# A change to a kernel

A Trainium2 kernel in raw Bass. Each change is traced through the code before it is run; then its result is given, and at the end why.

## The kernel

This version passes the check below. Parts that the changes do not touch are left out, as marked.

~~~python
import concourse.bass as bass
from concourse import mybir
from contextlib import ExitStack
def cond_seq_program(nc, x, expert1_col, expert1_row, expert2_col, expert2_row, angles, l1_w, l1_vec,
                     dom_w, rows, ln_rows, const_f, tokmask, params, param_at, out):
    f32, bf16, i32 = mybir.dt.float32, mybir.dt.bfloat16, mybir.dt.int32
    ALU, ACT, AX = mybir.AluOpType, mybir.ActivationFunctionType, mybir.AxisListType
    B, S, D = x.shape
    E1 = l1_w.shape[2]
    IC = l1_w.shape[3] // D
    A = param_at["down_wt"][2]
    E2 = dom_w.shape[0]
    R = param_at["gate_w1t"][2]
    Q = 4
    W = (B + E1 * (Q - 1)) // Q
    NSLOT = W * Q
    WP = -(-W // 4) * 4
    NP = 128
    SC = 8
    NX = S // SC
    PS = 3
    NPERM = (S + PS - 1) // PS
    NK = 4
    NY = 4
    GPQ = 4
    NQ = B * S // (NP * GPQ)
    TQ = NP * GPQ
    TWO_PI_HI, TWO_PI_LO = 6.28125, 0.0019353071795864769
    MAGIC = float(3 * 2 ** 22)
    EPS1, EPS2, EPS3 = 1e-12, 1e-5, 1e-8
    KNOB = min(max(1.0, 0.1), 1.0)
# ... lines 32 to 37 left out
    with ctx:
        def sb(name, shape, dt=f32):
            return ctx.enter_context(nc.sbuf_tensor(name, shape, dt))
        def sem(name):
            return ctx.enter_context(nc.semaphore(name))
        cst = sb("cst", [NP, c_n])
        def const(name, p=NP):
            a, b = c_at[name]
            return cst[0:p, a:b]
# ... lines 47 to 50 left out
        def param(name):
            p, a, n = param_at[name]
            return prm[0:p, a:a + n]
# ... lines 54 to 56 left out
        gw1, gb1, gw2, gb2, rwt = (param(n) for n in ("gate_w1t", "gate_b1", "gate_w2", "gate_b2", "resp_wt"))
        xb = sb("xb", [B, S, D])
        xr = sb("xr", [B, S, D])
        xT = sb("xT", [D, W, S, Q])
        bank = sb("bank", [D, 2, E1, IC * D])
        vec = sb("vec", [NP, E1, 2, D])
        oh16 = sb("oh16", [E1, WP], bf16)
        bo_rest, bo3 = sb("bo_rest", [E1, 2, D]), sb("bo3", [E1, 3, D], bf16)
        wi_st = sb("wi_st", [D, 2, IC * D])
        e1c_i, e2c_i = sb("e1c_i", [B, 1], i32), sb("e2c_i", [B, 1], i32)
        e1r_i, e2r_i = sb("e1r_i", [E1, B], i32), sb("e2r_i", [E2, B], i32)
        e1c, e1r, e2r = sb("e1c", [B, 1]), sb("e1r", [E1, B]), sb("e2r", [E2, B])
        e2f, e2g_i = sb("e2f", [B, 1]), sb("e2g_i", [B, 1], i32)
        oh1 = sb("oh1", [B, E1])
        oh1r = sb("oh1r", [E1, B])
        oh2r = sb("oh2r", [E2, B])
        cnt = sb("cnt", [E1, 4])
        start4 = sb("start4", [E1, 1])
        ohw = sb("ohw", [E1, 2, WP])
        rank = sb("rank", [B, 8])
        placed = sb("placed", [B, NSLOT])
        place = sb("place", [B, NSLOT])
        row_i = sb("row_i", [NP, W], i32)
        ew_i = sb("ew_i", [1, WP], i32)
        ang = sb("ang", [B, 12])
        biW = sb("biW", [D, IC, W])
        hT = sb("hT", [D, 2, IC * NP])
        bst, mv = sb("bst", [NP, 6]), sb("mv", [NP, 2, 2])
        ve, rstd = sb("ve", [NP, 2]), sb("rstd", [NP, 2])
        yg = sb("yg", [NP, D])
        y1 = sb("y1", [NP, NY, D])
        mhalf = sb("mhalf", [NP, GPQ])
        phalf = sb("phalf", [NP, 1])
        Z, Zp, Zs = sb("Z", [2 * A, 2 * A]), sb("Zp", [2 * A, 2 * A]), sb("Zs", [2 * A, 2 * A])
        gsv = sb("gsv", [2 * A, 8])
        dG = sb("dG", [B, A * A])
        dW = sb("dW", [NP, B // Q, Q, A])
        biasT = sb("biasT", [NP, B // Q])
        x1k = xb[:, :, :].rearrange("p s d -> p (s d)").rearrange("p (i n) -> p i n", i=NQ)
        x1T = sb("x1T", [D, 2, TQ])
        hid = sb("hid", [NP, 2, GPQ * S])
        eobd = sb("eobd", [NP, GPQ, Q, S])
        r2 = sb("r2", [NP, 2, TQ])
        bst2, mv2 = sb("bst2", [NP, GPQ, 6]), sb("mv2", [NP, 2, GPQ, 2])
        ln2s = sb("ln2s", [NP, 2, 4, GPQ])
        y2 = sb("y2", [NP, 2, TQ])
        lnr = sb("lnr", [NP, 2, D])
        x2T = sb("x2T", [D, 2, TQ])
        x2k = sb("x2k", [NP, NK, TQ])
        tt_s = sb("tt_s", [A, 2, A])
        uo_t, ur, vo = sb("uo_t", [A, D]), sb("ur", [A, A]), sb("vo", [D, A])
        vv, p1, fm = sb("vv", [A, A]), sb("p1", [A, D]), sb("fm", [A, D])
        M = sb("M", [D, D])
        rrow = sb("rrow", [1, 8, D])
        rsp = sb("rsp", [1, 2, 3, D], bf16)
        rb3, ones3 = sb("rb3", [3, 2, D], bf16), sb("ones3", [3, NP], bf16)
        hb2 = sb("hb2", [NP, 1])
        junk = sb("junk", [NP, 1])
        saf = sb("saf", [NP, 2, B // Q])
        pooled = sb("pooled", [D, 2, GPQ * Q])
        h1 = sb("h1", [R, 2, GPQ * Q])
        stg = sb("stg", [NP, 3, GPQ])
        stt_ = sb("stt_", [NP, 2, GPQ])
        oS = sb("oS", [NP, 2, GPQ, D])
        bk = [ctx.enter_context(nc.psum_tensor(f"bank{i}", [128, 512], f32)) for i in range(8)]
        names = """ld_const ld_ids ld_ang ld_mask ld_prm ld_wi ld_wo ld_vec ld_rows ld_ids2 ids_f oh1_done oh1r_done oh2r_done
            cnt_done wcount_a wcount_done start_mm start_done end_done ohw_a ohw_done rank_mm rank_done
            base_mm base_done place_done placed_done pl_mm pl_done ew_mm ew_done row_mm row_done bi_mm bi_done
            ang_a ang_b ang_c ang_d ang_e trig_done nst_done rot_a rot_done perm_mm perm_act perm_dve
            wi_staged mm1_done gelu_done mm2_done oh16_done bst_done mv_done ve_done rstd_done yg_done y1_done
            half_done junk_done gram_mm z_done piv_done zs_done gpow_done t0_done gadd_done grec_done t_done
            diag_done dpow_done dadd_done drec_done ts_done post_pe post_cp e2f_a e2f_done e2g_done
            dG_done dwd_done dW_zero dW_done bias_mm bias_done eobd_zero xp_done x1T_done down_done hid_done
            eo_mm eobd_done up_done r2_done bst2_done mv2_done ve2_done rstd2_done nmean2_done
            nmr2_done y2_done y2T_done x2T_done pool_done x2k_a x2k_done z_done3 h1_mm h1_done st_mm
            tanh_done sig_done st_done o_done out_done rrow_a rsp_a rsp_b rsp_c rsp_d rsp_done
            rb3_done hb2_done saf_a saf_done""".split()
        s = {n: sem(n) for n in names + [f"ld_x{k}" for k in range(NX)]
             + [f"ld_x1_{k}" for k in range(NQ)] + [f"y1_stored_{k}" for k in range(NY)]}
        def after(eng, name, n):
            if not isinstance(n, int) or n > 0:
                eng.wait_ge(s[name], n)
        def ld(eng, dst, src, name):
            eng.dma_start(dst, src).then_inc(s[name], 16)
        x1_dram = nc.dram_tensor("layer1_out", ((B + NSLOT) * S, D), f32, kind="Internal").ap()
        dw_dram = nc.dram_tensor("dw_by_batch", (B, A * A), f32, kind="Internal").ap()
        block = ctx.enter_context(nc.Block())
        H = [[bk[0], bk[1]], [bk[2], bk[3]]]
        OT = [bk[4], bk[5], bk[6]]
        Z3 = [bk[3], bk[5]]
        def expert_regs(eng, name):
            regs = [[eng.alloc_register(f"{name}{k}{j}") for j in range(4)] for k in range(2)]
            def load(w):
                if w % 4 == 0:
                    eng.load(regs[w // 4 % 2], ew_i[0:1, w:w + 4])
            def at(w):
                return eng.snap(regs[w // 4 % 2][w % 4], min_val=0, max_val=E1 - 1)
            return load, at
        SLOTS = W + 4
        POST = A + 1
        def load_x1(eng, first):
            for k in range(NY):
                eng.wait_ge(s[f"y1_stored_{k}"], 16 * len(range(k, W, NY)))
            for i in range(first, NQ, 2):
                ld(eng, x1k[:, i, :].rearrange("p (g d) -> p g d", g=GPQ),
                   x1_dram[TQ * i:TQ * (i + 1)].rearrange("(g p) d -> p g d", p=NP), f"ld_x1_{i}")
        @block.sync
        def _(sp):
            ld(sp, e1c_i[:, :], expert1_col, "ld_ids")
            ld(sp, ang[:, 0:2], angles, "ld_ang")
            for k in range(NX):
                ld(sp, xb[:, k * SC:(k + 1) * SC, :], x[:, k * SC:(k + 1) * SC, :], f"ld_x{k}")
            ld(sp, prm[:, :], params, "ld_prm")
            ld(sp, bank[:, 0, :, :], l1_w[:, 0], "ld_wi")
            ld(sp, bank[:, 1, :, :], l1_w[:, 1], "ld_wo")
            ld(sp, vec[:, :, :, :], l1_vec.partition_broadcast(NP), "ld_vec")
            ld(sp, e2c_i[:, :], expert2_col, "ld_ids2")
            ld(sp, e2r_i[:, :], expert2_row.partition_broadcast(E2), "ld_ids2")
            sp.wait_ge(s["dG_done"], 16)
            ld(sp, dw_dram, dG[:, :], "dwd_done")
            sp.wait_ge(s["dwd_done"], 16)
            sp.wait_ge(s["dW_zero"], 1)
            for q in range(Q):
                ld(sp, dW[A * q:A * q + A, :, q, :],
                   dw_dram.rearrange("(g q) (a o) -> q a g o", q=Q, a=A)[q], "dW_done")
            sp.wait_ge(s["rsp_done"], 3)
            for k in range(2):
                for j in range(3):
                    ld(sp, rb3[j:j + 1, k, :], rsp[0:1, k, j, :], "rb3_done")
            load_x1(sp, 0)
            for i in range(NQ):
                sp.wait_ge(s["o_done"], i + 1)
                after(sp, "out_done", 16 * i)
                sp.dma_start(out[Q * GPQ * i:Q * GPQ * (i + 1)].rearrange("(g q) s d -> (q s) g d", q=Q),
                             oS[:, i % 2, :, :]).then_inc(s["out_done"], 16)
            sp.wait_ge(s["out_done"], 16 * NQ)
        @block.gpsimd
        def _(pool):
            pool.memset(mhalf[:, :], -0.5)
            pool.memset(phalf[:, :], 0.5)
            pool.memset(ones3[:, :], 1.0).then_inc(s["half_done"], 1)
            pool.memset(eobd[:, :, :, :], 0.0).then_inc(s["eobd_zero"], 1)
            pool.memset(dW[:, :, :, :], 0.0).then_inc(s["dW_zero"], 1)
            pool.wait_ge(s["half_done"], 1)
            pool.wait_ge(s["row_done"], 1)
            for w in range(SLOTS):
                if w < A:
                    pool.wait_ge(s["piv_done"], w + 1)
                    pool.tensor_tensor(gsv[:, 0:1], Zp[:, w:w + 1], phalf[0:2 * A, :], ALU.pow)\
                        .then_inc(s["gpow_done"], 1)
                v = w - 3
                if 0 <= v < W:
                    pool.wait_ge(s["y1_done"], v + 1)
                    pool.indirect_dma_start(x1_dram, bass.IndirectOffsetOnAxis(row_i[:, v:v + 1], 0),
                                            y1[:, v % NY, :], None).then_inc(s[f"y1_stored_{v % NY}"], 16)
                v = w - 2
                if 0 <= v < W:
                    p = v % 2
                    pool.wait_ge(s["ve_done"], v + 1)
                    after(pool, "y1_done", v - 1)
                    pool.tensor_tensor(rstd[:, p:p + 1], ve[:, p:p + 1], mhalf[:, 0:1], ALU.pow)\
                        .then_inc(s["rstd_done"], 1)
                if w == 2:
                    pool.wait_ge(s["e2g_done"], 1)
                    pool.indirect_dma_start(dG[:, :], None, dom_w,
                                            bass.IndirectOffsetOnAxis(e2g_i[:, 0:1], 0)).then_inc(s["dG_done"], 16)
                if w == POST - 1:
                    pool.wait_ge(s["diag_done"], 1)
                    pool.tensor_tensor(gsv[:, 6:7], gsv[:, 5:6], phalf[0:2 * A, :], ALU.pow).then_inc(s["dpow_done"], 1)
            g2 = lnr[:, 0, :].rearrange("p (o d) -> p o d", o=1).broadcast_to([NP, GPQ, D])
            b2 = lnr[:, 1, :].rearrange("p (o d) -> p o d", o=1).broadcast_to([NP, GPQ, D])
            pool.wait_ge(s["ld_rows"], 16 * 2)
            for i in range(NQ + 1):
                if i < NQ:
                    p = i % 2
                    pool.wait_ge(s["mv2_done"], i + 1)
                    after(pool, "y2_done", i - 1)
                    pool.tensor_scalar(ln2s[:, p, 0, :], mv2[:, p, :, 1], EPS2, None, ALU.add).then_inc(s["ve2_done"], 1)
                    pool.tensor_scalar(ln2s[:, p, 2, :], mv2[:, p, :, 0], -1.0, None, ALU.mult).then_inc(s["nmean2_done"], 1)
                    pool.wait_ge(s["ve2_done"], i + 1)
                    pool.tensor_tensor(ln2s[:, p, 1, :], ln2s[:, p, 0, :], mhalf[:, :], ALU.pow).then_inc(s["rstd2_done"], 1)
                    pool.wait_ge(s["nmean2_done"], i + 1)
                    pool.wait_ge(s["rstd2_done"], i + 1)
                    pool.tensor_tensor(ln2s[:, p, 3, :], ln2s[:, p, 2, :], ln2s[:, p, 1, :], ALU.mult).then_inc(s["nmr2_done"], 1)
                if i >= 1:
                    k, p = i - 1, (i - 1) % 2
                    pool.wait_ge(s["y2_done"], k + 1)
                    after(pool, "o_done", k - NK + 1)
                    v = x2k[:, k % NK, :].rearrange("p (g d) -> p g d", g=GPQ)
                    pool.tensor_tensor(v, y2[:, p, :].rearrange("p (g d) -> p g d", g=GPQ), g2, ALU.mult).then_inc(s["x2k_a"], 1)
                    pool.wait_ge(s["x2k_a"], k + 1)
                    pool.tensor_tensor(v, v, b2, ALU.add).then_inc(s["x2k_done"], 1)
        quad = xr[:, :, :].rearrange("b s (k r) -> b s k r", r=4)
        quad_in = xb[:, :, :].rearrange("b s (k r) -> b s k r", r=4)
        @block.scalar
        def _(act):
# ... lines 253 to 271 left out
            def stage(w):
                act_load(w)
                e = act_expert(w)
                after(act, "mm1_done", 2 * (w - 1))
                act.activation(wi_st[:, w % 2, :], bank[:, 0, bass.ds(e, 1), :].rearrange("p o n -> p (o n)"), ACT.Copy)\
                   .then_inc(s["wi_staged"], 1)
# ... lines 278 to 289 left out
            def copies(n):
                act.wait_ge(s["post_pe"], n)
                for dst, src in (((tt_s[:, :, :].rearrange("k m r -> k (m r)"), bk[7][0:A, 0:2 * A]),),
                                 ((uo_t[:, :], bk[7][0:A, 0:D]), (ur[:, :], bk[7][0:A, D:D + A]),
                                  (vo[:, :], bk[7][:, D + A:D + 2 * A])),
                                 ((vv[:, :], bk[7][0:A, 0:A]), (p1[:, :], bk[7][0:A, A:A + D])),
                                 ((fm[:, :], bk[7][0:A, 0:D]),),
                                 ((M[:, :], bk[7][:, 0:D]),))[n - 1]:
                    last = act.activation(dst, src, ACT.Copy)
                last.then_inc(s["post_cp"], 1)
# ... lines 300 to 317 left out
            def gate_h1(k):
                act.wait_ge(s["h1_mm"], k + 1)
                after(act, "st_mm", k - 1)
                act.activation(h1[:, k % 2, :], bk[7][0:R, 0:GPQ * Q], ACT.Relu, bias=gb1[:, :],
                               scale=1.0 / S).then_inc(s["h1_done"], 1)
            def gate_tanh(k):
                act.wait_ge(s["st_mm"], k + 1)
                after(act, "sig_done", k)
                act.activation(stg[:, 0, :], bk[7][:, 64:64 + GPQ], ACT.Tanh, bias=hb2[:, :], scale=0.5)\
                   .then_inc(s["tanh_done"], 1)
            def x1_T(i):
                act.wait_ge(s["xp_done"], i + 1)
                after(act, "down_done", i - 1)
                act.activation(x1T[:, i % 2, :], bk[6][:, :], ACT.Copy).then_inc(s["x1T_done"], 1)
            def hidden(i):
                act.wait_ge(s["down_done"], i + 1)
                after(act, "eo_mm", i - 1)
                act.activation(hid[:, i % 2, :], bk[0][:, 0:GPQ * S], ACT.Gelu, bias=db4[:, :]).then_inc(s["hid_done"], 1)
            x1_T(0)
            hidden(0)
# ... lines 338 to 365 left out
        def _(dve):
            def split3(k, full, rest, parts):
                dve.tensor_copy(parts[:, 0, :], full).then_inc(s["rsp_a"], 1)
                dve.wait_ge(s["rsp_a"], k + 1)
                dve.tensor_tensor(rest[:, 0, :], full, parts[:, 0, :], ALU.subtract).then_inc(s["rsp_b"], 1)
                dve.wait_ge(s["rsp_b"], k + 1)
                dve.tensor_copy(parts[:, 1, :], rest[:, 0, :]).then_inc(s["rsp_c"], 1)
                dve.wait_ge(s["rsp_c"], k + 1)
                dve.tensor_tensor(rest[:, 1, :], rest[:, 0, :], parts[:, 1, :], ALU.subtract).then_inc(s["rsp_d"], 1)
                dve.wait_ge(s["rsp_d"], k + 1)
                dve.tensor_copy(parts[:, 2, :], rest[:, 1, :]).then_inc(s["rsp_done"], 1)
# ... lines 377 to 404 left out
            dve.tensor_scalar(cnt[:, 1:2], cnt[:, 3:4], MAGIC, -MAGIC, ALU.add, ALU.add).then_inc(s["wcount_done"], 1)
            dve.wait_ge(s["rank_mm"], 1)
            dve.tensor_tensor_reduce(out=rank[:, 0:E1], in0=bk[5][:, 0:E1], in1=oh1[:, :], scale=1.0, scalar=0.0,
                                     op0=ALU.mult, op1=ALU.add, accum_out=ang[:, 0:1]).then_inc(s["rank_done"], 1)
            dve.wait_ge(s["start_mm"], 1)
            dve.tensor_copy(cnt[:, 2:3], bk[4][0:E1, 500:501])
            dve.tensor_scalar(start4[:, :], bk[4][0:E1, 500:501], float(Q), None, ALU.mult).then_inc(s["start_done"], 1)
            dve.wait_ge(s["start_done"], 1)
            dve.tensor_tensor(cnt[:, 3:4], cnt[:, 2:3], cnt[:, 1:2], ALU.add).then_inc(s["end_done"], 1)
            dve.wait_ge(s["base_mm"], 1)
            dve.wait_ge(s["rank_done"], 1)
            dve.tensor_copy(ang[:, 1:2], bk[6][:, 0:1]).then_inc(s["base_done"], 1)
            dve.wait_ge(s["base_done"], 1)
            dve.tensor_scalar(place[:, :], const("slots"), ang[:, 0:1], ang[:, 1:2], ALU.subtract, ALU.is_equal)\
               .then_inc(s["place_done"], 1)
            dve.wait_ge(s["place_done"], 1)
            dve.scalar_tensor_tensor(placed[:, :], const("slots"), const("fromend"), place[:, :], ALU.add, ALU.mult)\
               .then_inc(s["placed_done"], 1)
            dve.tensor_scalar(ohw[:, 0, :], const("windows", E1), cnt[:, 2:3], None, ALU.is_ge)
            dve.wait_ge(s["end_done"], 1)
            dve.tensor_scalar(ohw[:, 1, :], const("windows", E1), cnt[:, 3:4], None, ALU.is_lt).then_inc(s["ohw_a"], 1)
            dve.wait_ge(s["ohw_a"], 1)
            dve.tensor_tensor(ohw[:, 0, :], ohw[:, 0, :], ohw[:, 1, :], ALU.mult).then_inc(s["ohw_done"], 1)
            dve.wait_ge(s["trig_done"], 1)
            dve.tensor_scalar(ang[:, 6:8], ang[:, 8:10], -1.0, None, ALU.mult).then_inc(s["nst_done"], 1)
            dve.wait_ge(s["nst_done"], 1)
            def perm_copy(k):
                dve.wait_ge(s["perm_mm"], k + 1)
                m = min(PS, S - k * PS)
                dve.tensor_copy(xT[:, :, k * PS:k * PS + m, :],
                                bk[k % 4][:, 0:m * NSLOT].rearrange("p (s w q) -> p w s q", s=m, q=Q)).then_inc(s["perm_dve"], 1)
            for k in range(NX):
                dve.wait_ge(s["rot_a"], k + 1)
                r = slice(k * SC, (k + 1) * SC)
                for o, i_, c in ((0, 1, 8), (1, 0, 6), (2, 3, 9), (3, 2, 7)):
                    last = dve.scalar_tensor_tensor(quad[:, r, :, o], quad_in[:, r, :, i_], ang[:, c:c + 1],
                                                    quad[:, r, :, o], ALU.mult, ALU.add)
                last.then_inc(s["rot_done"], 1)
                if k == 1:
                    dve.wait_ge(s["ew_mm"], 1)
                    dve.tensor_copy(ew_i[:, :], bk[5][0:1, 0:WP]).then_inc(s["ew_done"], 1)
                if k == 3:
                    dve.wait_ge(s["pl_mm"], 1)
                    dve.tensor_copy(pl_row[:, :], bk[6][0:1, 256:256 + NSLOT]).then_inc(s["pl_done"], 1)
            for k in range(1, NPERM, 2):
                perm_copy(k)
                if k == 5:
                    dve.wait_ge(s["row_mm"], 1)
                    dve.tensor_tensor(row_i[:, :], bk[6][:, 0:W], const("rowbase"), ALU.add)\
                       .then_inc(s["row_done"], 1)
            dve.wait_ge(s["gram_mm"], 1)
            dve.tensor_copy(Z[:, 0:A], bk[7][0:2 * A, 0:A])
            dve.tensor_copy(Z[:, A:2 * A], const("eye32", 2 * A)).then_inc(s["z_done"], 1)
            dve.tensor_copy(oh16[:, :], ohw[:, 0, :]).then_inc(s["oh16_done"], 1)
            split3(0, param("l1_bo"), bo_rest, bo3)
            dve.wait_ge(s["ew_done"], 1)
            dve_load, dve_expert = expert_regs(dve, "dve")
            dve.wait_ge(s["ld_vec"], 16)
            keep, rot = [0] * A, [(k + 1) % A for k in range(A)]
            def of_expert(w, k):
                return vec[:, bass.ds(dve_expert(w), 1), k, :].rearrange("p o d -> p (o d)")
            for w in range(SLOTS):
                j, v, u = w, w - 2, w - 3
                gs = j < A
                if gs:
                    dve.wait_ge(s["z_done"], j + 1)
                    dve.stream_shuffle(Zp[:, :], Z[:, :], keep).then_inc(s["piv_done"], 1)
                    dve.stream_shuffle(Zs[:, :], Z[:, :], rot).then_inc(s["zs_done"], 1)
                if 0 <= u < W:
                    dve.wait_ge(s["mv_done"], u + 1)
                    after(dve, "y1_done", u)
                    dve.scalar_tensor_tensor(yg[:, :], OT[u % 3][:, 0:NP], mv[:, u % 2, 0:1], of_expert(u, 0),
                                             ALU.subtract, ALU.mult).then_inc(s["yg_done"], 1)
                if gs:
                    dve.wait_ge(s["zs_done"], j + 1)
                    a0 = c_at["lastrow"][0]
                    dve.tensor_tensor(gsv[:, 1:2], Zs[:, j:j + 1], cst[0:2 * A, a0 + j:a0 + j + 1], ALU.mult)\
                       .then_inc(s["t0_done"], 1)
                if 0 <= u < W:
                    dve.wait_ge(s["yg_done"], u + 1)
                    dve.wait_ge(s["rstd_done"], u + 1)
                    if u >= NY:
                        dve.wait_ge(s[f"y1_stored_{u % NY}"], 16 * (u // NY))
                    dve.scalar_tensor_tensor(y1[:, u % NY, :], yg[:, :], rstd[:, u % 2:u % 2 + 1], of_expert(u, 1),
                                             ALU.mult, ALU.add).then_inc(s["y1_done"], 1)
                if 0 <= v < W:
                    dve_load(v)
                    dve.wait_ge(s["mm2_done"], v + 1)
                    dve.bn_stats(bst[:, :], OT[v % 3][:, 0:NP]).then_inc(s["bst_done"], 1)
                if gs:
                    dve.wait_ge(s["gpow_done"], j + 1)
                    dve.tensor_scalar(gsv[:, 2:3], gsv[:, 0:1], EPS3, None, ALU.add).then_inc(s["gadd_done"], 1)
                if gs:
                    dve.wait_ge(s["gadd_done"], j + 1)
                    dve.reciprocal(gsv[:, 3:4], gsv[:, 2:3]).then_inc(s["grec_done"], 1)
                if 0 <= v < W:
                    dve.wait_ge(s["bst_done"], v + 1)
                    dve.bn_aggr(mv[:, v % 2, :], bst[:, :]).then_inc(s["mv_done"], 1)
                if gs:
                    dve.wait_ge(s["grec_done"], j + 1)
                    dve.wait_ge(s["t0_done"], j + 1)
                    dve.tensor_scalar(gsv[:, 4:5], gsv[:, 1:2], gsv[:, 3:4], gsv[:, 3:4], ALU.mult, ALU.mult)\
                       .then_inc(s["t_done"], 1)
                if 0 <= v < W:
                    dve.wait_ge(s["mv_done"], v + 1)
                    after(dve, "rstd_done", v - 1)
                    dve.tensor_scalar(ve[:, v % 2:v % 2 + 1], mv[:, v % 2, 1:2], EPS1, None, ALU.add)\
                       .then_inc(s["ve_done"], 1)
                if gs:
                    dve.wait_ge(s["t_done"], j + 1)
                    dve.scalar_tensor_tensor(Z[:, :], Zp[:, :], gsv[:, 4:5], Zs[:, :], ALU.mult, ALU.add)\
                       .then_inc(s["z_done"], 1)
                if w == 1:
                    dve.wait_ge(s["ld_ids2"], 32)
                    dve.tensor_copy(e2f[:, :], e2c_i[:, :])
                    dve.tensor_copy(e2r[:, :], e2r_i[:, :]).then_inc(s["e2f_a"], 1)
                    dve.wait_ge(s["e2f_a"], 1)
                    dve.tensor_scalar(e2f[:, :], e2f[:, :], 1.0, 0.0, ALU.add, ALU.max)
                    dve.tensor_scalar(e2r[:, :], e2r[:, :], 1.0, 0.0, ALU.add, ALU.max).then_inc(s["e2f_done"], 1)
                    dve.wait_ge(s["e2f_done"], 1)
                    dve.tensor_scalar(e2g_i[:, :], e2f[:, :], float(E2 - 1), None, ALU.min).then_inc(s["e2g_done"], 1)
                    dve.tensor_scalar(oh2r[:, :], e2r[:, :], float(E2 - 1), const("part", E2), ALU.min, ALU.is_equal)\
                       .then_inc(s["oh2r_done"], 1)
                if w == 3:
                    dve.wait_ge(s["bias_mm"], 1)
                    dve.tensor_copy(biasT[:, :], bk[7][:, 64:64 + B // Q]).then_inc(s["bias_done"], 1)
                if w == POST - 1:
                    dve.wait_ge(s["z_done"], A + 1)
# ... lines 533 to 551 left out
            dve.tensor_scalar(saf[:, 0, :], saf[:, 1, :], 0.5 * KNOB, 0.5 * KNOB, ALU.mult, ALU.add).then_inc(s["saf_done"], 1)
            dve.wait_ge(s["saf_done"], 1)
            def pool_sum(k):
                p = k % 2
                dve.wait_ge(s["x2T_done"], k + 1)
                after(dve, "h1_mm", k - 1)
                dve.reduce_sum(pooled[:, p, :], x2T[:, p, :].rearrange("p (b s) -> p b s", s=S), axis=AX.X)\
                   .then_inc(s["pool_done"], 1)
            def finish(k):
                p = k % 2
                dve.wait_ge(s["tanh_done"], k + 1)
                dve.tensor_scalar(stg[:, 1, :], stg[:, 0, :], 0.5, 0.5, ALU.mult, ALU.add).then_inc(s["sig_done"], 1)
                dve.wait_ge(s["sig_done"], k + 1)
                dve.tensor_tensor(stt_[:, p, :], stg[:, 1, :], saf[:, 0, GPQ * k:GPQ * (k + 1)], ALU.mult)\
                   .then_inc(s["st_done"], 1)
                dve.wait_ge(s["st_done"], k + 1)
                dve.wait_ge(s["z_done3"], k + 1)
                dve.wait_ge(s["x2k_done"], k + 1)
                after(dve, "out_done", 16 * (k - 1))
                for g in range(GPQ):
                    last = dve.scalar_tensor_tensor(oS[:, p, g, :], Z3[k % 2][:, g * D:(g + 1) * D], stt_[:, p, g:g + 1],
                                                    x2k[:, k % NK, g * D:(g + 1) * D], ALU.mult, ALU.add)
                last.then_inc(s["o_done"], 1)
            dve.wait_ge(s["eobd_zero"], 1)
            for i in range(NQ + 4):
                if i < NQ:
                    dve.wait_ge(s["eo_mm"], i + 1)
                    after(dve, "up_done", i)
                    for q in range(Q):
                        bb = biasT[A * q:A * q + A, GPQ * i:GPQ * (i + 1)].rearrange("p (g o) -> p g o", o=1)\
                            .broadcast_to([A, GPQ, S])
                        last = dve.tensor_tensor(eobd[A * q:A * q + A, :, q, :],
                                                 bk[1][A * q:A * q + A, 0:GPQ * S].rearrange("p (g s) -> p g s", g=GPQ),
                                                 bb, ALU.add)
                    last.then_inc(s["eobd_done"], 1)
                if i >= 4:
                    finish(i - 4)
                if i < NQ:
                    p = i % 2
                    dve.wait_ge(s["up_done"], i + 1)
                    dve.wait_ge(s[f"ld_x1_{i}"], 16)
                    after(dve, "y2_done", i - 1)
                    after(dve, "mv2_done", i)
                    dve.tensor_tensor(r2[:, p, :], bk[2][:, :], x1k[:, i, :], ALU.add).then_inc(s["r2_done"], 1)
                    dve.wait_ge(s["r2_done"], i + 1)
                    for g in range(GPQ):
                        dve.bn_stats(bst2[:, g, :], r2[:, p, g * D:(g + 1) * D]).then_inc(s["bst2_done"], 1)
                    after(dve, "nmean2_done", i - 1)
                    for g in range(GPQ):
                        dve.wait_ge(s["bst2_done"], GPQ * i + g + 1)
                        last = dve.bn_aggr(mv2[:, p, g, :], bst2[:, g, :])
                    last.then_inc(s["mv2_done"], 1)
                if 0 <= i - 2 < NQ:
                    pool_sum(i - 2)
        @block.tensor
        def _(pe):
            mm = pe.matmul
            pe.wait_ge(s["oh1_done"], 1)
            mm(bk[5][:, 0:E1], const("before"), oh1[:, :], start=True, stop=True).then_inc(s["rank_mm"], 1)
            pe.wait_ge(s["wcount_done"], 1)
            mm(bk[4][0:E1, 500:501], const("before8", E1), cnt[:, 1:2], start=True, stop=True).then_inc(s["start_mm"], 1)
            pe.wait_ge(s["start_done"], 1)
            mm(bk[6][:, 0:1], oh1r[:, :], start4[:, :], start=True, stop=True).then_inc(s["base_mm"], 1)
            pe.wait_ge(s["ohw_done"], 1)
            pe.wait_ge(s["rank_done"], 1)
            mm(bk[5][0:1, 0:WP], const("part", E1), ohw[:, 0, :], start=True, stop=True).then_inc(s["ew_mm"], 1)
            pe.wait_ge(s["place_done"], 1)
            for k in range(NPERM):
                for t in range(k * PS, min(S, (k + 1) * PS)):
                    if t % SC == 0:
                        pe.wait_ge(s["rot_done"], t // SC + 1)
                    if t == k * PS and k >= 4:
                        pe.wait_ge(s["perm_act" if k % 2 == 0 else "perm_dve"], k // 2 - 1)
                    last = mm(bk[k % 4][:, (t - k * PS) * NSLOT:(t - k * PS + 1) * NSLOT], xr[:, t, :], place[:, :],
                              start=True, stop=True)
                last.then_inc(s["perm_mm"], 1)
                if k == 1:
                    pe.wait_ge(s["placed_done"], 1)
                    mm(bk[6][0:1, 256:256 + NSLOT], const("ones"), placed[:, :], start=True, stop=True)\
                        .then_inc(s["pl_mm"], 1)
                if k == 3:
                    pe.wait_ge(s["pl_done"], 1)
                    pe.wait_ge(s["ld_mask"], 16)
                    for q in range(Q):
                        last = mm(bk[6][:, 0:W], mask[:, q * NP:(q + 1) * NP],
                                  pl_row[:, :].rearrange("o (w q) -> o w q", q=Q)[:, :, q], start=(q == 0),
                                  stop=(q == Q - 1))
                    last.then_inc(s["row_mm"], 1)
            pe.wait_ge(s["ld_prm"], 16)
            for m in range(2):
                last = mm(bk[7][A * m:A * m + A, 0:A], uv_s[:, m * A:(m + 1) * A], uv_s[:, m * A:(m + 1) * A], start=True, stop=True)
            last.then_inc(s["gram_mm"], 1)
            for c in range(IC):
                last = mm(bk[4][:, c * W:(c + 1) * W], bi_s[:, c * D:(c + 1) * D], ohw[:, 0, 0:W], start=True, stop=True)
            last.then_inc(s["bi_mm"], 1)
            pe.wait_ge(s["perm_act"], (NPERM + 1) // 2)
            pe.wait_ge(s["perm_dve"], NPERM // 2)
            pe.wait_ge(s["bi_done"], 1)
            pe.wait_ge(s["ew_done"], 1)
            pe.wait_ge(s["oh16_done"], 1)
            pe.wait_ge(s["rsp_done"], 1)
            pe_load, pe_expert = expert_regs(pe, "pe")
            def up_to_tokens(w):
                pe_load(w)
                e = pe_expert(w)
                after(pe, "yg_done", w - 2)
                for k in range(3):
                    mm(OT[w % 3][:, 0:NP], oh16[:, w:w + 1].broadcast_to([E1, NP]), bo3[:, k, :], start=(k == 0), stop=False)
                mm(OT[w % 3][:, 0:NP], xT[:, w, :, :].rearrange("p s q -> p (s q)"), ident, start=False, stop=False)
                for c in range(IC):
                    pe.wait_ge(s["gelu_done"], w * IC + c + 1)
                    last = mm(OT[w % 3][:, 0:NP], hT[:, w % 2, c * NP:(c + 1) * NP],
                              bank[:, 1, bass.ds(e, 1), c * D:(c + 1) * D].rearrange("p o d -> p (o d)"),
                              start=False, stop=(c == IC - 1))
                last.then_inc(s["mm2_done"], 1)
            def post(n):
                t7 = bk[7]
                if n == 1:
                    pe.wait_ge(s["ts_done"], 1)
                    last = pe.transpose(t7[0:A, 0:2 * A], Zs[:, 0:A], cst[0:2 * A, 0:2 * A])
                elif n == 2:
                    pe.wait_ge(s["post_cp"], 1)
                    mm(t7[0:A, 0:D], tt_s[:, 0, :], uvt_s[:, 0:D], start=True, stop=True)
                    mm(t7[0:A, D:D + A], uvt_s[:, 0:A], tt_s[:, 0, :], start=True, stop=True)
                    last = mm(t7[:, D + A:D + 2 * A], uvt_s[:, D:2 * D], tt_s[:, 1, :], start=True, stop=True)
                elif n == 3:
                    pe.wait_ge(s["post_cp"], 2)
                    mm(t7[0:A, 0:A], vo[:, :], vo[:, :], start=True, stop=True)
                    last = mm(t7[0:A, A:A + D], ur[:, :], rwt[:, :], start=True, stop=True)
                elif n == 4:
                    pe.wait_ge(s["post_cp"], 3)
                    last = mm(t7[0:A, 0:D], vv[:, :], p1[:, :], start=True, stop=True)
                else:
                    pe.wait_ge(s["post_cp"], 4)
                    last = mm(t7[:, 0:D], uo_t[:, :], fm[:, :], start=True, stop=True)
                last.then_inc(s["post_pe"], 1)
            for w in range(SLOTS):
                if w < W:
                    pe.wait_ge(s["wi_staged"], w + 1)
                    for c in range(IC):
                        if c % 2 == 0:
                            after(pe, "gelu_done", (w - 2) * IC + c + 2)
                        last = mm(H[w % 2][c // 2][:, (c % 2) * NP:(c % 2 + 1) * NP], wi_st[:, w % 2, c * D:(c + 1) * D],
                                  xT[:, w, :, :].rearrange("p s q -> p (s q)"), start=True, stop=True)
                        if c % 2 == 1:
                            last.then_inc(s["mm1_done"], 1)
# ... lines 698 to 701 left out
                if w == 2:
                    pe.wait_ge(s["oh2r_done"], 1)
                    pe.wait_ge(s["z_done"], 1)
                    for q in range(Q):
                        mm(bk[7][A * q:A * q + A, 64:64 + B // Q], dbt[:, :], oh2r[:, q:B:Q], start=True, stop=False)
                        last = mm(bk[7][A * q:A * q + A, 64:64 + B // Q], det[:, :], oh2r[:, q:B:Q], start=False, stop=True)
                    last.then_inc(s["bias_mm"], 1)
                if POST < w <= POST + 5:
                    post(w - POST)
            def load_T(i):
                pe.wait_ge(s[f"ld_x1_{i}"], 16)
                after(pe, "x1T_done", i)
                for g in range(GPQ):
                    last = pe.transpose(bk[6][:, g * D:(g + 1) * D], x1k[:, i, g * D:(g + 1) * D], ident)
                last.then_inc(s["xp_done"], 1)
            def down(i):
                pe.wait_ge(s["x1T_done"], i + 1)
                after(pe, "hid_done", i)
                v = x1T[:, i % 2, :].rearrange("p (g q s) -> p g q s", g=GPQ, q=Q)
                for q in range(Q):
                    last = mm(bk[0][A * q:A * q + A, 0:GPQ * S], dwt[:, :], v[:, :, q, :], start=True, stop=True)
                last.then_inc(s["down_done"], 1)
            def expert(i):
                pe.wait_ge(s["hid_done"], i + 1)
                after(pe, "eobd_done", i)
                for g in range(GPQ):
                    last = mm(bk[1][:, g * S:(g + 1) * S], dW[:, GPQ * i + g, :, :].rearrange("p q o -> p (q o)"),
                              hid[:, i % 2, g * S:(g + 1) * S], start=True, stop=True)
                last.then_inc(s["eo_mm"], 1)
            def bias(bank_, k):
                mm(bank_[:, :], ones3[:, :], rb3[:, k, :].rearrange("k (o d) -> k o d", o=1).broadcast_to([3, GPQ, D]),
                   start=True, stop=False)
            def up(i):
                after(pe, "r2_done", i)
                bias(bk[2], 0)
                pe.wait_ge(s["eobd_done"], i + 1)
                for g in range(GPQ):
                    last = mm(bk[2][:, g * D:(g + 1) * D], eobd[:, g, :, :].rearrange("p q s -> p (q s)"), ut4[:, :],
                              start=False, stop=(g == GPQ - 1))
                last.then_inc(s["up_done"], 1)
            def back(i):
                pe.wait_ge(s["y2_done"], i + 1)
                after(pe, "x2T_done", i)
                for g in range(GPQ):
                    last = pe.transpose(bk[4][:, g * D:(g + 1) * D], y2[:, i % 2, g * D:(g + 1) * D], ident)
                last.then_inc(s["y2T_done"], 1)
            def response(i):
                if i == 0:
                    pe.wait_ge(s["post_cp"], 5)
                pe.wait_ge(s["pool_done"], i + 1)
                after(pe, "tanh_done", i)
                mm(bk[7][0:R, 0:GPQ * Q], gw1[:, :], pooled[:, i % 2, :], start=True, stop=True).then_inc(s["h1_mm"], 1)
                after(pe, "o_done", i - 1)
                bias(Z3[i % 2], 1)
                for g in range(GPQ):
                    last = mm(Z3[i % 2][:, g * D:(g + 1) * D], x2T[:, i % 2, g * D:(g + 1) * D], M[:, :], start=False,
                              stop=(g == GPQ - 1))
                last.then_inc(s["z_done3"], 1)
            def strength(i):
                pe.wait_ge(s["h1_done"], i + 1)
                for q in range(Q):
                    last = mm(bk[7][S * q:S * q + S, 64:64 + GPQ], gw2[:, 0:1].broadcast_to([R, S]),
                              h1[:, i % 2, q:GPQ * Q:Q], start=True, stop=True)
                last.then_inc(s["st_mm"], 1)
            pe.wait_ge(s["rb3_done"], 16 * 6)
            pe.wait_ge(s["dW_done"], 16 * Q)
            load_T(0)
            down(0)
            load_T(1)
            for i in range(NQ + 4):
                if i < NQ:
                    expert(i)
                if 0 <= i - 4:
                    strength(i - 4)
                if 0 <= i - 2 < NQ:
                    back(i - 2)
                if i + 1 < NQ:
                    down(i + 1)
                if i + 2 < NQ:
                    load_T(i + 2)
                if i < NQ:
                    up(i)
                if 0 <= i - 3 < NQ:
                    response(i - 3)
def kernel(**inputs):
    import numpy as np
    import concourse.bacc as bacc
    from concourse import mybir
    from concourse.bass_utils import run_bass_kernel_spmd
    a = {k: np.asarray(v) for k, v in inputs.items()}
    f = np.float32
    B, S, D = a["x"].shape
    E1, E2 = a["L1_cond_Wi"].shape[0], a["L2_cond_expert_W"].shape[0]
    A = a["L2_cond_down_W"].shape[0]
    Q = 4
    W = (B + E1 * (Q - 1)) // Q
    NSLOT = W * Q
    p = np.arange(128)
    lastrow = np.where((p[:, None] % A) <= A - 2 - np.arange(A)[None], -1.0, 0.0)
    WP = -(-W // 4) * 4
    tokmask = np.concatenate([-S * (p[None] % Q == q) for q in range(Q)], axis=1).astype(f)
    rowbase = S * (B + Q * np.arange(W)[None] + p[:, None] % Q) + p[:, None] // Q
    const = np.concatenate([
        np.eye(128), (p[:, None] < p[None, :]), np.tile(np.arange(NSLOT), (128, 1)), np.tile(np.arange(E1), (128, 1)),
        p[:, None], lastrow, np.eye(A)[p % A], (p[:, None] < np.arange(E1)[None]),
        np.tile(np.arange(WP), (128, 1)), B - p[:, None], rowbase, np.ones((128, 1))],
        axis=1).astype(f)
    eye = np.eye(A, dtype=f).reshape(1, A * A)
    wt = a["L2_cond_expert_W"].transpose(0, 2, 1).reshape(E2, A * A)
    zero = np.zeros((1, A), f)
    emb = a["L2_cond_domain_emb"]
    l1_w = np.stack([a["L1_cond_Wi"].transpose(1, 0, 2),
                     a["L1_cond_Wo"].reshape(E1, -1, 128, D).transpose(2, 0, 1, 3).reshape(128, E1, -1)], axis=1)
    l1_vec = np.stack([a["L1_cond_gamma"], a["L1_cond_beta"]], axis=1)
    parts = {
        "uv": np.concatenate([a["L3_cond_U"], a["L3_cond_V"]], axis=1),
        "uv_t": np.concatenate([a["L3_cond_U"].T, a["L3_cond_V"].T], axis=1),
        "l1_bi": a["L1_cond_bi"], "l1_bo": a["L1_cond_bo"],
        "down_wt": a["L2_cond_down_W"].T, "down_b4": np.tile(a["L2_cond_down_b"], Q).reshape(Q * A, 1),
        "up_t4": np.tile(a["L2_cond_up_W"].T, (Q, 1)),
        "dom_b": np.concatenate([zero, a["L2_cond_expert_b"], zero]),
        "dom_e": np.concatenate([emb[:1], emb, emb[-1:]]),
        "ln_cols": np.stack([a["L2_cond_ln_gamma"], a["L2_cond_ln_beta"]], axis=1),
        "gate_w1t": a["L3_cond_gate_w1"].T, "gate_b1": a["L3_cond_gate_b1"].reshape(-1, 1),
        "gate_w2": a["L3_cond_gate_w2"].reshape(-1, 1), "gate_b2": np.tile(a["L3_cond_gate_b2"].reshape(1, 1), (128, 1)),
# ... lines 827 to 847 left out
    for name, v in ins.items():
        v = np.ascontiguousarray(v)
        arrays[f"in_{name}"] = v
        args[name] = nc.dram_tensor(f"in_{name}", v.shape, mybir.dt.from_np(v.dtype), kind="ExternalInput").ap()
    out = nc.dram_tensor("out_0", (B, S, D), mybir.dt.float32, kind="ExternalOutput").ap()
# ... lines 853 to 856 left out
~~~

## The check

Each version is built for the chip and then run in the instruction-level simulator with its race detector on. The run must end, and the outputs must be finite and agree with the reference within bounds. A version can fail by a data race, a semaphore race, a deadlock, NaN or inf, wrong values, a read of memory that it has not written, or a refusal by the build. The simulator fills memory that was never written with NaN and refuses most reads of bytes that still belong to an earlier tile.

## Change 1, to the kernel above

~~~diff
--- before.py
+++ after.py
@@ -111,6 +111,7 @@
         rsp = sb("rsp", [1, 2, 3, D], bf16)
         rb3, ones3 = sb("rb3", [3, 2, D], bf16), sb("ones3", [3, NP], bf16)
         hb2 = sb("hb2", [NP, 1])
+        zeros = sb("zeros", [NP, 512])
         junk = sb("junk", [NP, 1])
         saf = sb("saf", [NP, 2, B // Q])
         pooled = sb("pooled", [D, 2, GPQ * Q])
@@ -126,7 +127,7 @@
             wi_staged mm1_done gelu_done mm2_done oh16_done bst_done mv_done ve_done rstd_done yg_done y1_done
             half_done junk_done gram_mm z_done piv_done zs_done gpow_done t0_done gadd_done grec_done t_done
             diag_done dpow_done dadd_done drec_done ts_done post_pe post_cp e2f_a e2f_done e2g_done
-            dG_done dwd_done dW_zero dW_done bias_mm bias_done eobd_zero xp_done x1T_done down_done hid_done
+            dG_done dwd_done dW_zero dW_done bias_mm bias_done eobd_zero zeros_done xp_done x1T_done down_done hid_done
             eo_mm eobd_done up_done r2_done bst2_done mv2_done ve2_done rstd2_done nmean2_done
             nmr2_done y2_done y2T_done x2T_done pool_done x2k_a x2k_done z_done3 h1_mm h1_done st_mm
             tanh_done sig_done st_done o_done out_done rrow_a rsp_a rsp_b rsp_c rsp_d rsp_done
@@ -192,6 +193,7 @@
             sp.wait_ge(s["out_done"], 16 * NQ)
         @block.gpsimd
         def _(pool):
+            pool.memset(zeros[:, :], 0.0).then_inc(s["zeros_done"], 1)
             pool.memset(mhalf[:, :], -0.5)
             pool.memset(phalf[:, :], 0.5)
             pool.memset(ones3[:, :], 1.0).then_inc(s["half_done"], 1)
@@ -459,7 +461,6 @@
             split3(0, param("l1_bo"), bo_rest, bo3)
             dve.wait_ge(s["ew_done"], 1)
             dve_load, dve_expert = expert_regs(dve, "dve")
-            dve.wait_ge(s["ld_vec"], 16)
             keep, rot = [0] * A, [(k + 1) % A for k in range(A)]
             def of_expert(w, k):
                 return vec[:, bass.ds(dve_expert(w), 1), k, :].rearrange("p o d -> p (o d)")
@@ -470,6 +471,8 @@
                     dve.wait_ge(s["z_done"], j + 1)
                     dve.stream_shuffle(Zp[:, :], Z[:, :], keep).then_inc(s["piv_done"], 1)
                     dve.stream_shuffle(Zs[:, :], Z[:, :], rot).then_inc(s["zs_done"], 1)
+                if u == 0:
+                    dve.wait_ge(s["ld_vec"], 16)
                 if 0 <= u < W:
                     dve.wait_ge(s["mv_done"], u + 1)
                     after(dve, "y1_done", u)
@@ -606,15 +609,22 @@
         @block.tensor
         def _(pe):
             mm = pe.matmul
+            def keep_warm(n):
+                for _ in range(n):
+                    mm(bk[7][:, :], zeros[:, 0:NP], zeros[:, :], start=True, stop=True)
+            pe.wait_ge(s["zeros_done"], 1)
+            keep_warm(3)
             pe.wait_ge(s["oh1_done"], 1)
             mm(bk[5][:, 0:E1], const("before"), oh1[:, :], start=True, stop=True).then_inc(s["rank_mm"], 1)
             pe.wait_ge(s["wcount_done"], 1)
             mm(bk[4][0:E1, 500:501], const("before8", E1), cnt[:, 1:2], start=True, stop=True).then_inc(s["start_mm"], 1)
             pe.wait_ge(s["start_done"], 1)
             mm(bk[6][:, 0:1], oh1r[:, :], start4[:, :], start=True, stop=True).then_inc(s["base_mm"], 1)
+            keep_warm(1)
             pe.wait_ge(s["ohw_done"], 1)
             pe.wait_ge(s["rank_done"], 1)
             mm(bk[5][0:1, 0:WP], const("part", E1), ohw[:, 0, :], start=True, stop=True).then_inc(s["ew_mm"], 1)
+            keep_warm(1)
             pe.wait_ge(s["place_done"], 1)
             for k in range(NPERM):
                 for t in range(k * PS, min(S, (k + 1) * PS)):
@@ -764,6 +774,8 @@
                               h1[:, i % 2, q:GPQ * Q:Q], start=True, stop=True)
                 last.then_inc(s["st_mm"], 1)
             pe.wait_ge(s["rb3_done"], 16 * 6)
+            pe.wait_ge(s["y1_done"], W)
+            keep_warm(5)
             pe.wait_ge(s["dW_done"], 16 * Q)
             load_T(0)
             down(0)
~~~

### Trace

1. Hunks in order.
- `zeros` is a new SBUF tensor, `[NP, 512]` f32, 2048 bytes per partition.
- `zeros_done` is a new semaphore.
- Pool gains `memset(zeros)` as its first instruction, incrementing `zeros_done` by 1.
- DVE: `wait_ge(ld_vec, 16)` moves from before the slot loop to `if u == 0`, that is slot w = 3.
- PE: `keep_warm(n)` issues n matmuls over all of `bk[7]`, 512 columns by 128 partitions. It is called with 3 at the start after `zeros_done`, with 1 after `base_mm`, and with 1 after `ew_mm`.
- PE, after the slot loop: after `rb3_done` comes a new wait `y1_done >= W`, then `keep_warm(5)`, then the old `dW_done` wait.

2. Sizes. `down` writes `bk[0][A * q:A * q + A]` for q up to 3 on 128 partitions, so A = 32 fits. TQ = 512 = GPQ*Q*S gives S = 32. With B = 128 (`place` and x are contracted over B, and `const("before")` is 128 by 128), W = (128 + 3*E1)//4. E1 is not printed. `mm(bk[k % 4][:, ... NSLOT])` with PS = 3 needs 3*4*W <= 512, so W <= 42. E1 = 8 would give W = 38 and SLOTS = 42. POST = 33, so `post(n)` runs in PE slots 34 to 38.

3. Is `keep_warm` a legal matmul? Stationary is `zeros[:, 0:128]`, 128 by 128. Moving is `zeros[:, :]`, 128 by 512. Output is 512 fp32 columns, exactly one 2 KiB bank, with start and stop set. Both operands are f32 in SBUF. It is legal, and 0*0 is finite.

4. Who writes `zeros` before PE reads it? Pool's memset increments `zeros_done` on completion, and PE waits for 1 before its first `keep_warm`. The later calls follow in PE program order. Pool waits for nothing before that memset, so PE cannot block there. The increment sits on the memset itself, so it signals completion.

5. Do the following Pool instructions depend on it? `mhalf`, `phalf` and `ones3` are different bytes. `half_done` still sits on the `ones3` memset, as before. Space grows by 2 KiB, and the large tensors (bank near 32 KiB at E1 = 8, xT about 19 KiB, xb, xr and dW 16 KiB each) leave room. One more semaphore should fit: the list holds under 150 names.

6. The moved `ld_vec` wait. `vec` is read through `of_expert`, and only in `scalar_tensor_tensor` under `0 <= u < W`, with u = w - 3. Slots 0, 1 and 2 have u < 0 and read no vec. In slot 3, u == 0 meets the wait before the yg instruction. Slot 4 onward follows in DVE order. `dve_load(v)` at w = 2 reads `ew_i`, covered by the retained `ew_done` wait. No read of vec escapes.

7. The first `keep_warm(3)` on `bk[7]`. No earlier printed PE instruction writes that bank. Its first printed reader is DVE's `tensor_copy(Z[:, 0:A], bk[7]...)` behind `gram_mm`. The Gram matmuls come after all five early dummies on PE, and matmuls complete in program order, so gram_mm = 1 implies the dummies are done.

8. Do the early dummies disturb has_written state? Each uses start=True, which clears the bank's bits over the written quadrants. The Gram matmuls also use start=True on their own regions, and no accumulation group is open in bank 7 then. The single dummies after `base_mm` and `ew_mm` touch bank 7 only, while the rank, start, base and ew results are in banks 5, 4 and 6. This place closes.

9. Does `y1_done >= W` hang PE? y1_done reaches W at u = W-1, DVE slot W+2. That needs `mm2_done` W, which PE issues within its slot loop before this point, and `rstd_done` from Pool. DVE's path to it also needs `y1_stored_*`, which Pool supplies. None of these needs a PE instruction behind the new wait. In addition, `load_T(0)` already needed ld_x1_0, which SP issues only after all windows were stored. The wait adds no cycle in the printed code.

10. Now `keep_warm(5)` against the last users of bank 7. The last PE writer there is `post(5)`: `mm(t7[:, 0:D], uo_t, fm)` then `post_pe` = 5. Its reader is ScalarE in `copies(5)`: wait `post_pe >= 5`, then `activation(M[:, :], bk[7][:, 0:D], ACT.Copy)`, then `post_cp` = 5. What makes PE wait for that read before writing zeros over columns 0:512? In the printed PE code, post(2) to post(5) wait for post_cp 1 to 4 only. The one wait for 5 is in `response`: `if i == 0: pe.wait_ge(s["post_cp"], 5)`. That is reached at i = 3 of the final loop, long after `keep_warm(5)`.

11. Could `y1_done >= W` imply post_cp = 5? y1 of window 37 (with W = 38) needs mm2 of window 37 and hence ScalarE's Gelu of that window, then DVE and Pool work. `post(5)` is in PE slot 38, after mm1 of window 37 in slot 37. Where ScalarE places `copies(5)` relative to its Gelus is in the left-out lines 300 to 317. It cannot finish before PE's slot 38. If the last Gelu is ahead of it, nothing on the y1 path passes through it. A larger W, such as 41 or 42, could put a later Gelu behind `copies(5)` and order them, so this depends on E1.

12. Could `rb3_done >= 96` imply it? SP issues six loads after `rsp_done >= 3`. `rsp_done` comes from DVE's `split3`, whose later calls are in lines 533 to 551. They split rows into `rsp`. The printed parts of split3 wait only on rsp_a to rsp_d. Nothing printed ties the rows to M. That code also comes after the DVE's diagonal work, which leads to `ts_done`, earlier than post(1), so the natural order puts it before, not after, copies(5). A hidden wait on post_cp there cannot be excluded.

13. Consequence if unordered. PE writes bank 7, all quadrants, while ScalarE may read the same bank. The Trainium skill's PSUM page says a TensorE write and a ScalarE read on one bank and quadrant at once collide, and nothing arbitrates. If the dummy landed first, M would become zero. A likely timing lets the copy finish earlier, but timing is no ordering, and the race detector looks for the missing one.

14. The other bank 7 readers before that: DVE's Gram copy behind `gram_mm` and its bias copy at w == 3 precede, in DVE order, the slots leading to `ts_done` and y1_done W, so they are ordered. copies(1) to copies(4) are covered by the post_cp waits. After `keep_warm(5)`, `h1_mm` and `st_mm` write later on PE with start=True and are unaffected.

15. Weighing: the operands, the zeros memset, the moved vec wait and the early dummies all close. The one open place is `keep_warm(5)` overwriting bank 7 with no printed wait for `post_cp` 5. Whether an unseen ScalarE position or a large E1 covers it is the remaining doubt. The forecast is a data race between the PE dummies and ScalarE's read of M's bank.

Verdict before the run: it fails with a data race (chance of passing: 30 in 100).

### Result

The version failed with a data race.

~~~text
PsumBankConflict: PSUM bank conflict (core 0): PE WRITE(bank7) and the earlier Activation READ(bank7) both use PSUM bank 7, partitions 0-31, and nothing orders them: the earlier instruction is Activation instruction #221 and engine PE is only synchronized with Activation instructions through #220.
Prior Instruction I-1270 : ACT Activation wait:S[post_pe]>=5 out=[dt.float32@M_set:[[128, 128], [1, 128]]] in=[dt.float32@bank7_set:[[512, 128], [1, 128]], 0, 1, 0] func=ActivationFunctionType.Copy  update:S[post_cp]++1
Current Instruction I-5515 :  PE Matmult wait:S[y1_done]>=38 out=[dt.float32@bank7_set:[[512, 128], [1, 512]]] in=[dt.float32@zeros_set:[[512, 128], [1, 512]], dt.float32@zeros_set:[[512, 128], [1, 128]]] start_tensor_calc=True stop_tensor_calc=True tile_size=(128, 128) tile_position=(0, 0) 
~~~

## Trying a fix

Step 10 found this fault, and step 11 its W = 38 case: Activation instruction #221, waiting on post_pe >= 5, is the copy into M, and PE's first dummy matmul after y1_done >= 38 is ordered only through #220. A repair has to make PE wait for post_cp 5 before keep_warm(5).

~~~diff
--- before.py
+++ after.py
@@ -776,4 +776,5 @@
             pe.wait_ge(s["rb3_done"], 16 * 6)
             pe.wait_ge(s["y1_done"], W)
+            pe.wait_ge(s["post_cp"], 5)
             keep_warm(5)
             pe.wait_ge(s["dW_done"], 16 * Q)
~~~

The increment of post_cp to 5 sits on the reading copy itself, so the wait orders the dummies after it. That copy needs only post(5), which PE issues earlier, and ScalarE's own order, so no cycle is likely. The DVE read of the bias precedes y1_done 38 in DVE order. The later wait in response becomes redundant but harmless. A reader of bank 7 in a left-out line is the remaining risk. Chance of passing: 88 in 100.

The patched version passed the check.

The run confirms that the added `post_cp` wait at 5 closes the race and that the check finds no further fault; the patched version was not run on a chip. The patch cures the fault. It is one repair and not the only one, as "has to" above suggests: the dummies could also stand behind the `post_cp` wait in `response`, or write a bank whose last readers PE has already waited for. The patch gives up an overlap: `load_T(0)` could be issued before the copy into `M` had finished, and now waits for it. The old wait in `response` is redundant. The moved `ld_vec` wait and the early dummies were not tested alone.

## Why change 1 failed

The rule comes from the code and the message: a wait orders only what leads to the increments it counts, and neither `y1_done` nor `rb3_done` is shown to follow the copy into `M`. Before the change, the next printed PE write to `bk[7]` after `post(5)` came in `response`, behind its wait for `post_cp` 5.

A chip is exposed too: the Trainium skill's PSUM page says that a TensorE write meeting a ScalarE read in one bank and quadrant raises an error and can make the read return wrong data. A write landing first would leave `M` zero.

The trace in hindsight. Step 10 decided it. Recounted with the E1 = 8 of step 2: W = (128 + 24)//4 = 38, SLOTS = 42, and `post` in slots 34 to 38; the message confirms W, though not E1. The result settles the doubts of steps 11 and 12: at this size neither the Gelu chain nor the `rb3_done` chain orders the copy. Those two steps leaned on left-out lines for the place of `copies(5)` and of the later `split3` calls, and step 11's remark on W of 41 or 42 stays a guess. The run of the patched version showed no second fault.

To carry over. When dummy matmuls are added on PE, list each other engine's last access to the bank they overwrite, and find before them a PE wait that orders that access: a wait for its own increment, or for one that can come only after it. A wait that stands later in the PE stream, as `post_cp` 5 does here, protects nothing earlier.
